# A change to a kernel

A Trainium2 kernel in raw Bass. Each change is traced through the code before it is run; then its result is given, and at the end why.

## The inputs

From the reference program:

~~~python
kernel_name = 'mk_macaron_d1_jaxref_r4_edfe48'
_drawn_inputs = setup_inputs
def setup_inputs(seed: int=0):
    np.random.seed(seed)
    _w = jnp.asarray
    def _L0_attn_setup():
        import jax, jax.numpy as jnp
        import numpy as np
        B, T, D = (2, 512, 256)
        H = 16
        HD = D // H
        WINDOW = 128
        N_GLOBAL = 1
        SCALE = 1.0 / np.sqrt(HD)
        def _attend_mask(T):
            idx = jnp.arange(T)
            dist = jnp.abs(idx[:, None] - idx[None, :])
            attend = dist <= WINDOW
            glb = idx < N_GLOBAL
            attend = attend | glb[:, None] | glb[None, :]
            return attend
        key = jax.random.key(seed)
        ks = jax.random.split(key, 5)
        scale_w = 1.0 / np.sqrt(D)
        return {'x': jax.random.normal(ks[0], (B, T, D), dtype=jnp.float32), 'Wq': jax.random.normal(ks[1], (D, D), dtype=jnp.float32) * scale_w, 'Wk': jax.random.normal(ks[2], (D, D), dtype=jnp.float32) * scale_w, 'Wv': jax.random.normal(ks[3], (D, D), dtype=jnp.float32) * scale_w, 'Wo': jax.random.normal(ks[4], (D, D), dtype=jnp.float32) * scale_w}
    _L0_attn_in = _L0_attn_setup()
    def _L0_ffn_setup():
        import jax, jax.numpy as jnp
        import numpy as np
        CAPACITY_FACTOR = 1.25
        key = jax.random.key(seed)
        ks = jax.random.split(key, 6)
        B, S, H, E = (4, 1024, 256, 8)
        scale = 1.0 / np.sqrt(H)
        return {'tokens': jax.random.normal(ks[0], (B, S, H), dtype=jnp.float32), 'gate_w': jax.random.normal(ks[1], (E, H), dtype=jnp.float32) * scale, 'w1': jax.random.normal(ks[2], (E, H, H), dtype=jnp.float32) * scale, 'b1': jax.random.normal(ks[3], (E, H), dtype=jnp.float32) * 0.01, 'w2': jax.random.normal(ks[4], (E, H, H), dtype=jnp.float32) * scale, 'b2': jax.random.normal(ks[5], (E, H), dtype=jnp.float32) * 0.01}
    _L0_ffn_in = _L0_ffn_setup()
    _d = {'L0_attn_x': _L0_attn_in['x'], 'L0_attn_Wq': _L0_attn_in['Wq'], 'L0_attn_Wk': _L0_attn_in['Wk'], 'L0_attn_Wv': _L0_attn_in['Wv'], 'L0_attn_Wo': _L0_attn_in['Wo'], 'L0_ffn_gate_w': _L0_ffn_in['gate_w'], 'L0_ffn_w1': _L0_ffn_in['w1'], 'L0_ffn_b1': _L0_ffn_in['b1'], 'L0_ffn_w2': _L0_ffn_in['w2'], 'L0_ffn_b2': _L0_ffn_in['b2']}
    _x0 = _d['L0_attn_x']
    _d['L0_attn_x'] = jax.random.normal(jax.random.fold_in(jax.random.key(seed), 1), (4, 2048, 256), dtype=_x0.dtype)
    del _x0
    return _d
def setup_inputs(seed=0):
    import zlib
    import numpy as np
    out = dict(_drawn_inputs(seed))
    spreads = {}
    factors = {}
    for name, (base, spread) in spreads.items():
        noise = np.random.default_rng([zlib.crc32(name.encode()), seed]).standard_normal(out[name].shape)
        drawn = base * np.exp(spread * noise) if base else spread * noise
        out[name] = jnp.asarray(drawn.astype(out[name].dtype))
    for name, factor in factors.items():
        out[name] = (out[name] * factor).astype(out[name].dtype)
    return out
~~~

## The kernel

This version passes the check below. Parts that the changes do not touch are left out, as marked.

~~~python
import concourse.bass as bass
from concourse import mybir
from contextlib import ExitStack
FP32 = mybir.dt.float32
BF16 = mybir.dt.bfloat16
I32 = mybir.dt.int32
ALU = mybir.AluOpType
ACT = mybir.ActivationFunctionType
AX = mybir.AxisListType
B, T, D = 4, 2048, 256
H, HD = 16, 16
E = 8
# ... lines 13 to 15 left out
LOGIT_SCALE = 0.25
WINDOW = 128
P = 128
NT = T // P
KC = D // P
HG = 4
NG = H // HG
SP = 32
# ... lines 24 to 29 stand in the diff
C_IDENT = 0
C_BAND = C_IDENT + P
C_PICK = C_BAND + 3 * WIN
C_DIAG = C_PICK + NG * SP
C_RANK = C_DIAG + H * VW
C_END = C_RANK + E
def build(nc, x, wqk, wback, wv, wo, gate, w1, b1, w2, b2, consts, x1, out):
    ctx = ExitStack()
    with ctx:
        def sb(name, shape, dt=FP32):
            return ctx.enter_context(nc.sbuf_tensor(name, shape, dt))
        q_stack = [sb(f"q_stack{i}", [P, HG, T], BF16) for i in range(2)]
        k_stack = [sb(f"k_stack{i}", [P, HG, T + 2 * WINDOW], BF16) for i in range(2)]
        xnT = sb("xnT", [P, KC, T])
        v_sb = sb("v_sb", [P, NT, H * VW + SP - VW])
# ... lines 45 to 51 stand in the diff
        wv_sb = sb("wv_sb", [P, KC, D])
        wo_sb = sb("wo_sb", [P, KC, D])
        gate_sb = sb("gate_sb", [P, KC, SP])
        con = sb("con", [P, C_END])
        ones = sb("ones", [P, P])
        neg_half = sb("neg_half", [P, 4])
        v0_all = sb("v0_all", [P, H * VW])
        o_raw = sb("o_raw", [P, 4 * P])
# ... lines 60 to 62 left out
        s0T = sb("s0T", [P, NT, H])
        row_max = sb("row_max", [P, NG, HG, NT])
        p0_arg = sb("p0_arg", [P, NT, HG])
        p0 = sb("p0", [P, NG, NT, HG])
        neg_max = [sb(f"neg_max{i}", [NT * HG, P], BF16) for i in range(3)]
        neg_rest = sb("neg_rest", [NT * HG, P])
        logits = sb("logits", [P, B * NT, E])
        stats = sb("stats", [P, 4, 6])
        mean_var = sb("mean_var", [P, NT, 2])
# ... lines 72 to 84 stand in the diff
        sg_arg = probs_flat[:, 3584:3840].rearrange("p (m h) -> p m h", h=H)
        masked_o0 = probs_flat[:, 3840:3840 + H * VW]
        o0_row = probs_flat[0:1, 4112:4112 + H * VW]
        pgT = probs_flat[:, 4400:4400 + NT * SP].rearrange("p (m c) -> p m c", c=SP)
        uw = probs_flat[:, 4912:4912 + KC * SP].rearrange("p (k c) -> p k c", k=KC)
# ... lines 90 to 93 left out
        pick = con[:, C_PICK:C_PICK + NG * SP].rearrange("p (g c) -> p g c", g=NG)
        diag = con[:, C_DIAG:C_DIAG + H * VW]
        rank = con[:, C_RANK:C_RANK + E]
        v_heads = v_sb[:, :, 0:H * VW].rearrange("p t (h c) -> p t h c", c=VW)
        bank = [ctx.enter_context(nc.psum_tensor(f"bank{i}", [P, 512], FP32)) for i in range(2)]
# ... lines 99 to 104 stand in the diff
                 "proj_in_psum", "proj_in_sbuf", "proj_psum", "x2_ready", "stored",
                 "pe_step", "dve_step", "act_step", "pool_step",
                 "misc_full", "misc_free", "piece1_ready", "piece2_ready", "piece3_ready", "slots_ready",
                 "stack00", "stack01", "stack10", "stack11", "a_full", "a_free",
# ... lines 109 to 114 left out
        S = sems
        def reset():
            nc.all_engine_barrier(sems_to_clear=range(min(nums), max(nums) + 1))
        with nc.Block() as block:
            @block.sync
            def _(sp):
                for dst, src in ((con[:, :], consts), (wqk_sb[:, :, :, :], wqk), (wback_sb[:, :, :], wback),
                                 (wv_sb[:, :, :], wv), (wo_sb[:, :, :], wo), (gate_sb[:, :, 0:E], gate)):
                    sp.dma_start(dst, src).then_inc(S["consts_in"], 16)
                sp.wait_ge(S["consts_in"], 6 * 16)
# ... lines 125 to 130 left out
        def norm_block(ntiles, load=None, gate_to=None, values=False, project=False, store=None):
            chunks = ntiles // 4
            pairs = ntiles // 2
            with nc.Block() as block:
                @block.sync
                def _(sp):
                    if load:
                        load(sp)
                    if store:
                        for c in range(chunks):
                            sp.wait_ge(S["x2_ready"], 2 * c + 2)
                            sp.dma_start(store(c), x_b[:, 4 * c:4 * c + 4, :]).then_inc(S["stored"], 16)
# ... lines 143 to 151 stand in the diff
                            dve.wait_ge(S["xnT_psum"], 2 * c - 2)
                        for t in range(4 * c, 4 * c + 4):
                            dve.tensor_scalar(xn[:, t % 8, :], x_b[:, t, :], mean_var[:, t, 0:1],
                                              rstd[:, t:t + 1], ALU.subtract, ALU.mult)\
# ... lines 156 to 163 left out
                    for c in range(chunks):
                        if project:
                            dve.wait_ge(S[f"x_in{c}"], 16)
                            for u in (2 * c, 2 * c + 1):
                                dve.wait_ge(S["proj_psum"], u + 1)
                                dve.tensor_tensor(
                                    x_b[:, 2 * u:2 * u + 2, :],
                                    s_banks[:, 2 + u % 2, :].rearrange("p (t d) -> p t d", t=2),
                                    x_b[:, 2 * u:2 * u + 2, :], ALU.add).then_inc(S["x2_ready"], 1)
# ... lines 173 to 177 left out
                        for t in range(4 * c, 4 * c + 4):
                            dve.bn_stats(stats[:, t % 4, :], x_b[:, t, :]).then_inc(S["stats_ready"], 1)
# ... lines 180 to 200 left out
                def _(pool):
                    for c in range(chunks):
                        pool.wait_ge(S["moments_ready"], 4 * c + 4)
                        pool.tensor_scalar(var_eps[:, 4 * c:4 * c + 4], mean_var[:, 4 * c:4 * c + 4, 1],
                                           EPS, None, ALU.add).then_inc(S["eps_added"], 1)
# ... lines 206 to 209 left out
                def _(act):
                    def take_attnT(u):
# ... lines 212 to 214 left out
                        act.activation(attnT[:, u % 2, :, :],
                                       s_banks[:, u % 2, :].rearrange("p (k n) -> p k n", k=KC),
                                       ACT.Copy).then_inc(S["proj_in_sbuf"], 1)
                    def take_xnT(u):
                        act.wait_ge(S["xnT_psum"], u + 1)
                        act.activation(xnT[:, :, 2 * P * u:2 * P * (u + 1)],
                                       bank[u % 2][:, :].rearrange("p (k n) -> p k n", k=KC),
                                       ACT.Copy).then_inc(S["xnT_ready"], 1)
# ... lines 223 to 228 left out
                            take_xnT(2 * c - 3)
                    if gate_to is not None:
                        act.wait_ge(S["gate_psum"], 1)
                        act.activation(strip_rows, misc[:, :], ACT.Copy).then_inc(S["gate_rows"], 1)
# ... lines 233 to 240 stand in the diff
                            for i in range(2):
                                last = pe.transpose(s_banks[:, u % 2, k * 2 * P + i * P:k * 2 * P + (i + 1) * P],
                                                    attn[:, 2 * u + i, k * P:(k + 1) * P], ident)
                        last.then_inc(S["proj_in_psum"], 1)
                    def project_out(u):
# ... lines 246 to 248 left out
                        for i in range(2):
                            for k in range(KC):
                                last = pe.matmul(s_banks[:, 2 + u % 2, i * D:(i + 1) * D],
                                                 attnT[:, u % 2, k, i * P:(i + 1) * P], wo_sb[:, k, :],
                                                 start=(k == 0), stop=(k == KC - 1))
                        last.then_inc(S["proj_psum"], 1)
                    def transpose_pair(u):
# ... lines 256 to 258 left out
                        for k in range(KC):
                            for i in range(2):
                                last = pe.transpose(bank[u % 2][:, k * 2 * P + i * P:k * 2 * P + (i + 1) * P],
                                                    xn[:, (2 * u + i) % 8, k * P:(k + 1) * P], ident)
                        last.then_inc(S["xnT_psum"], 1)
                    def values_pair(u):
# ... lines 265 to 267 left out
                        for i in range(2):
                            for k in range(KC):
                                last = pe.matmul(s_banks[:, u % 2, i * D:(i + 1) * D],
# ... lines 271 to 286 left out
                    if gate_to is not None:
                        pe.wait_ge(S["xnT_ready"], pairs)
                        for k in range(KC):
                            for g in range(4):
                                last = pe.matmul(misc[SP * g:SP * (g + 1), :], gate_sb[:, k, :],
# ... lines 292 to 297 left out
                        for c in range(4):
                            last = pe.transpose(s_banks[:, 3, P * c:P * (c + 1)],
# ... lines 300 to 364 left out
        def experts(src, dst):
# ... lines 366 to 375 left out
            with nc.Fori(0, N // 512) as c:
                norm_block(4, load=lambda sp: sp.dma_start(x_b[:, 0:4, :], chunk_of(src, c))
                           .then_inc(S["x_in0"], 16))
                with nc.Fori(0, E) as e:
                    kept = nc.values_load(flags[0:1, bass.ds(e, 1)], min_val=0, max_val=1)
                    with nc.If(kept != 0):
                        with nc.Block() as block:
# ... lines 383 to 390 left out
                            def _(pe):
                                pe.wait_ge(S["consts_in"], 64)
                                for f in range(KC):
                                    for k in range(KC):
                                        last = pe.matmul(bank[f][:, :], w1_sb[:, k, f * P:(f + 1) * P],
# ... lines 396 to 431 left out
        def first_token_block():
            with nc.Block() as block:
                @block.tensor
                def _(pe):
                    for g in range(NG):
                        for k in range(KC):
                            last = pe.matmul(bank[0][:, g:g + 1], wqk_sb[:, g, k, :], xnT[:, k, 0:1],
# ... lines 439 to 444 left out
                    for k in range(KC):
                        for g in range(NG):
                            last = pe.matmul(bank[1][:, k * SP:(k + 1) * SP], wback_sb[:, g, k * P:(k + 1) * P],
# ... lines 448 to 450 left out
                    for k in range(KC):
                        for g in range(4):
                            last = pe.matmul(misc[SP * g:SP * (g + 1), :], uw[:, k, :],
# ... lines 454 to 457 left out
                    for c in range(4):
                        last = pe.transpose(s_banks[:, 0, P * c:P * (c + 1)],
# ... lines 460 to 468 left out
                    for m in range(NT):
                        s = m // 4
                        tile = 4 * (m % 4) + m // 4
                        last = pe.matmul(s_banks[SP * s:SP * (s + 1), 1, 0:H * VW], pgT[:, m, :],
# ... lines 473 to 490 left out
                def _(dve):
                    dve.wait_ge(S["pe_step"], 1)
                    for g in range(NG):
                        dve.tensor_scalar(first_scaled[:, g, :], pick[:, g, :], bank[0][:, g:g + 1], None,
                                          ALU.mult).then_inc(S["dve_step"], 1)
                    dve.wait_ge(S["pe_step"], 3)
                    dve.tensor_copy(uw[:, :, :], bank[1][:, 0:KC * SP].rearrange("p (k c) -> p k c", k=KC))\
                       .then_inc(S["dve_step"], 1)
                    dve.wait_ge(S["act_step"], 1)
                    dve.tensor_reduce(small[:, 0:1], strip_rows, AX.X, ALU.max)\
                       .then_inc(S["dve_step"], 1)
                    dve.wait_ge(S["pe_step"], 5)
                    cols = s_banks[:, 0, :].rearrange("p (c g e) -> p c g e", c=4, g=4)
                    dve.tensor_copy(s0T[:, :, :].rearrange("p (g c) h -> p g c h", g=4),
                                    cols.rearrange("p c g e -> p g c e")[:, :, :, H:2 * H])\
                       .then_inc(S["dve_step"], 1)
                    dve.wait_ge(S["pe_step"], 6)
                    dve.tensor_reduce(small[0:1, 32:32 + SP],
                                      bank[0][0:1, 128:256].rearrange("p (g e) -> p e g", g=4),
                                      AX.X, ALU.max).then_inc(S["dve_step"], 1)
                    dve.wait_ge(S["pe_step"], 7)
                    dve.tensor_copy(small[:, 8:8 + H], bank[1][:, 256:256 + H])\
                       .then_inc(S["dve_step"], 1)
                    dve.wait_ge(S["dve_step"], NG + 5)
                    dve.tensor_tensor(sg_arg,
                                      s_banks[:, 0, :].rearrange("p (m e) -> p m e", m=NT)[:, :, 0:H],
                                      small[:, 8:8 + H].unsqueeze(1).to_broadcast([P, NT, H]),
                                      ALU.subtract).then_inc(S["dve_step"], 1)
                    dve.tensor_copy(v0_all[:, :], o_bank[:, 0:H * VW])
                    dve.wait_ge(S["pe_step"], 8)
                    dve.tensor_tensor(masked_o0, s_banks[:, 1, 0:H * VW], diag, ALU.mult)\
                       .then_inc(S["dve_step"], 1)
                    dve.wait_ge(S["pe_step"], 9)
                    dve.tensor_copy(o0_row, s_banks[0:1, 2, 0:H * VW])\
                       .then_inc(S["dve_step"], 1)
                    dve.wait_ge(S["dve_step"], NG + 8)
# ... lines 527 to 562 stand in the diff
        MAX_STACKED = 16 * 3
        def stack_sem(g, half):
            return S[f"stack{g % 2}{half}"]
        def stacked(g):
            return 16 * STACK_DMAS * (g // 2 + 1)
        def band_block():
            with nc.Block() as block:
                @block.sync
                def _(sp):
# ... lines 572 to 583 stand in the diff
                    for k in range(STEPS):
                        for kind, n in events(k):
                            if kind == "MAX":
                                sp.wait_ge(S["max_piece"], 3 * n + 3)
                                for i in range(3):
                                    sp.dma_start(q_stack[n % 2][KROWS + i:KROWS + i + 1, :, :], neg_max[i][:, :])\
                                      .then_inc(S["max_stacked"], 16)
# ... lines 591 to 597 stand in the diff
                    used = [0]
                    def misc_bank():
# ... lines 600 to 630 stand in the diff
                                pe.wait_ge(S["a_free"], NT * HG * (n + 1))
                                misc_bank()
                                pe.transpose(misc[0:NT * HG, 0:P],
# ... lines 634 to 653 stand in the diff
                                if n % 4 == 0 and n:
                                    pe.wait_ge(S["o_copied"], n // 4)
                                keys = [j for j in (i - 1, i, i + 1) if 0 <= j < NT]
                                for j in keys:
                                    for h in range(HG):
                                        head = HG * g + h
                                        last = pe.matmul(
                                            o_bank[SP * h:SP * (h + 1), P * (i % 4):P * (i % 4 + 1)],
                                            v_sb[:, j, VW * head:VW * head + SP],
# ... lines 663 to 669 stand in the diff
                                    last = pe.transpose(misc[:, P * i:P * (i + 1)], o_raw[:, P * i:P * (i + 1)],
                                                        ident)
                                last.then_inc(S["misc_full"], 1)
# ... lines 673 to 678 stand in the diff
                            act.wait_ge(stack_sem(g - 1, c // 2), stacked(g - 1))
                        act.wait_ge(S["misc_full"], used[0])
                        act.activation(piece[c // 2][:, 0, 512 * (c % 2):512 * (c % 2 + 1)], misc[:, :], ACT.Copy)\
                           .then_inc(S["piece1_ready"], 1)
                    for c in range(4):
# ... lines 684 to 690 stand in the diff
                                act.wait_ge(S["p0_arg_ready"], n + 1)
# ... lines 692 to 714 stand in the diff
                        n = 4 * g + c
                        if g >= 1:
# ... lines 717 to 734 stand in the diff
                                                       base=0, pattern=[[0, HG], [1, P]],
                                                       channel_multiplier=-1).then_inc(S["band_ready"], 1)
                                if j < NT - 1:
                                    part = probs[:, j % 4, :, 2 * P:3 * P]
# ... lines 739 to 745 stand in the diff
                                    pool.wait_ge(S["o_added"], n)
                                pool.tensor_tensor(
                                    glob_term[:, :, :, :],
                                    v0_all[:, VW * HG * g:VW * HG * (g + 1)]
                                    .rearrange("p (o h c) -> p o h c", o=1, c=VW).to_broadcast([P, 4, HG, VW]),
                                    p0[:, g, 4 * quartet:4 * quartet + 4, :].unsqueeze(3)
                                    .to_broadcast([P, 4, HG, VW]), ALU.mult).then_inc(S["glob_ready"], 1)
                @block.vector
                def _(dve):
                    used = [0]
                    def split(g, c):
                        n = 4 * g + c
                        used[0] += 1
                        half = piece[c // 2]
                        cols = slice(512 * (c % 2), 512 * (c % 2 + 1))
                        dve.wait_ge(S["piece1_ready"], n + 1)
                        if n >= 2:
                            dve.wait_ge(S["piece3_ready"], n - 1)
                        dve.tensor_tensor(rest[:, c % 2, :], misc[:, :], half[:, 0, cols], ALU.subtract)\
                           .then_inc(S["misc_free"], 1)
# ... lines 766 to 800 stand in the diff
                            elif kind == "MAX":
                                used[0] += 1
                                if n:
                                    dve.wait_ge(S["max_stacked"], MAX_STACKED * n)
                                    dve.wait_ge(S["p0_ready"], n)
                                dve.wait_ge(S["misc_full"], used[0])
                                turned = misc[0:NT * HG, 0:P]
                                dve.tensor_scalar(neg_max[0][:, :], turned, -1.0, None, ALU.mult)\
                                   .then_inc(S["max_piece"], 1)
                                dve.wait_ge(S["a_free"], NT * HG * (n + 1))
# ... lines 811 to 821 left out
                                dve.wait_ge(S["misc_free"], used[0])
                                dve.tensor_copy(neg_max[1][:, :], neg_rest[:, :]).then_inc(S["max_piece"], 1)
                                dve.wait_ge(S["max_piece"], 3 * n + 2)
                                dve.tensor_tensor(neg_max[2][:, :], neg_rest[:, :], neg_max[1][:, :],
                                                  ALU.subtract).then_inc(S["max_piece"], 1)
                            elif kind == "OUT":
                                g, quartet = divmod(n, 4)
                                used[0] += 1
                                dve.wait_ge(S["misc_full"], used[0])
                                dve.wait_ge(S["glob_ready"], n + 1)
                                if n:
                                    dve.wait_ge(S["attn_ready"], n)
# ... lines 834 to 839 left out
                                dve.reciprocal(recip[:, :, :], o_add[:, :, :, HD]).then_inc(S["misc_free"], 1)
                                dve.wait_ge(S["misc_free"], used[0])
                                dve.tensor_tensor(
                                    attn[:, 4 * quartet:4 * quartet + 4, HG * HD * g:HG * HD * (g + 1)]
                                    .rearrange("p t (h c) -> p t h c", c=HD),
# ... lines 845 to 850 stand in the diff
        first_any = route()
        with nc.If(first_any != 0):
            experts(x, x1)
        with nc.Block() as block:
            @block.gpsimd
            def _(pool):
                for s in range(2):
                    pool.memset(q_stack[s][KROWS:P, :, :], 0.0).then_inc(S["pool_step"], 1)
                    pool.memset(k_stack[s][KROWS:P, :, :], 0.0).then_inc(S["pool_step"], 1)
                    pool.memset(k_stack[s][0:KROWS, :, 0:WINDOW], 0.0).then_inc(S["pool_step"], 1)
                    pool.memset(k_stack[s][0:KROWS, :, WINDOW + T:], 0.0).then_inc(S["pool_step"], 1)
                pool.wait_ge(S["pool_step"], 8)
                pool.memset(k_stack[0][KROWS:KROWS + 3, :, :], 1.0).then_inc(S["pool_step"], 1)
                pool.memset(k_stack[1][KROWS:KROWS + 3, :, :], 1.0).then_inc(S["pool_step"], 1)
# ... lines 865 to 881 left out
def constants():
# ... lines 883 to 895 left out
    for p in range(P):
        for g in range(NG):
            half, row = divmod(p, HG * HD)
# ... lines 899 to 938 left out
~~~

## The check

Each version is built for the chip and then run in the instruction-level simulator with its race detector on. The run must end, and the outputs must be finite and agree with the reference within bounds. A version can fail by a data race, a semaphore race, a deadlock, NaN or inf, wrong values, a read of memory that it has not written, or a refusal by the build. The simulator fills memory that was never written with NaN and refuses most reads of bytes that still belong to an earlier tile.

## Change 1, to the kernel above

~~~diff
--- before.py
+++ after.py
@@ -24,6 +24,8 @@
 VW = HD + 1
 WIN = 2 * WINDOW + SP
 TERMS = 6
+SLOTS = TERMS + 1
+SLOT_PIECE2, SLOT_PIECE3 = 2, 5
 KROWS = HD * TERMS
 HALF = T // 2
 MASKED = -1.0e30
@@ -45,7 +47,7 @@
         probs = sb("probs", [P, 4, HG, 3 * P])
         attn = sb("attn", [P, NT, D])
         x_b = sb("x_b", [P, NT, D])
-        piece0 = sb("piece0", [P, TERMS, HALF], BF16)
+        piece0 = sb("piece0", [P, SLOTS, HALF], BF16)
         rest = sb("rest", [P, 2, 512])
         wqk_sb = sb("wqk_sb", [P, NG, KC, P])
         wback_sb = sb("wback_sb", [P, NG, D])
@@ -72,13 +74,12 @@
         var_eps = sb("var_eps", [P, NT])
         rstd = sb("rstd", [P, NT])
         small = sb("small", [P, 64])
-        junk = sb("junk", [P, 2, WIN], BF16)
-        o0_norm = sb("o0_norm", [1, H, HD])
         flags = sb("flags", [1, E + 1], I32)
         probs_flat = probs[:, :, :, :].rearrange("p a h n -> p (a h n)")
         attn_flat = attn[:, :, :].rearrange("p t d -> p (t d)")
         piece = [piece0[:, :, :], x_b[:, :, :].rearrange("p t d -> p (t d)").bitcast(BF16)
-                 [:, 0:TERMS * HALF].rearrange("p (s n) -> p s n", s=TERMS)]
+                 [:, 0:SLOTS * HALF].rearrange("p (s n) -> p s n", s=SLOTS)]
+        o0_norm = x_b[0:1, NT - 1, :].rearrange("p (h c) -> p h c", c=HD)
         xn = probs_flat[:, 0:8 * D].rearrange("p (t d) -> p t d", t=8)
         attnT = probs_flat[:, 2048:3072].rearrange("p (s k n) -> p s k n", s=2, k=KC)
         strip_rows = probs_flat[:, 3072:3584]
@@ -99,6 +100,8 @@
         s_banks = ctx.enter_context(nc.psum_tensor("s_banks", [P, 4, 512], FP32))
         o_bank = ctx.enter_context(nc.psum_tensor("o_bank", [P, 512], FP32))
         misc = ctx.enter_context(nc.psum_tensor("misc", [P, 512], FP32))
+        a_ring = [bank[0], bank[1], s_banks[:, 3, :]]
+        S_RING = 3
         names = ["x_in0", "x_in1", "x_in2", "x_in3", "consts_in", "filled", "stats_ready", "moments_ready",
                  "eps_added", "rstd_ready", "xn_ready", "xnT_psum", "xnT_ready", "v_psum", "v_ready",
                  "gate_psum", "gate_rows", "gate_cols", "logits_ready",
@@ -143,9 +146,6 @@
                         sp.wait_ge(S["stored"], 16 * chunks)
                 @block.vector
                 def _(dve):
-                    if project:
-                        dve.tensor_copy(attn[0:1, 0, :], o0_norm[0:1, :, :].rearrange("p h c -> p (h c)"))\
-                           .then_inc(S["dve_step"], 1)
                     def normalise(c):
                         dve.wait_ge(S["rstd_ready"], c + 1)
                         if c >= 2:
@@ -233,8 +233,6 @@
                 @block.tensor
                 def _(pe):
                     def project_pair(u):
-                        if u == 0:
-                            pe.wait_ge(S["dve_step"], 1)
                         if u >= 2:
                             pe.wait_ge(S["proj_in_sbuf"], u - 1)
                         for k in range(KC):
@@ -527,36 +525,57 @@
                     heads = o0_row.rearrange("p (h c) -> p h c", c=VW)
                     dve.reciprocal(small[0:1, 48:48 + H], heads[:, :, HD]).then_inc(S["dve_step"], 1)
                     dve.wait_ge(S["dve_step"], NG + 9)
-                    dve.tensor_tensor(o0_norm[0:1, :, :], heads[:, :, 0:HD],
+                    dve.tensor_tensor(o0_norm, heads[:, :, 0:HD],
                                       small[0:1, 48:48 + H].unsqueeze(2).to_broadcast([1, H, HD]), ALU.mult)
             reset()
         A_STEPS = NG * NT
-        LAG_B, LAG_PV, LAG_OUT = NT + 3, NT + 5, NT + 6
+        LAG_B, LAG_PV, LAG_OUT = NT + 3, NT + 6, NT + 7
         STEPS = A_STEPS + LAG_OUT + 1
-        QK_AT = {3: 0, 6: 1, 9: 2, 12: 3}
-        SLOTS_AT = {8: 0, 14: 1}
+        QK_AT = {3: 0, 7: 1, 11: 2, 15: 3}
+        SLOTS_AT = {9: (0, (0, 1)), 10: (0, (2, 3)), 17: (1, (0, 1)), 18: (1, (2, 3))}
         def band_count(n):
             g, j = divmod(n, NT)
             return g * (2 * NT - 2) + min(1 + 2 * j, 2 * NT - 2)
+        def next_groups(k, at):
+            return [g for g in range(1, NG) if k - NT * (g - 1) == at]
         def events(k):
-            if k < A_STEPS:
-                yield "A", k
-                g, t = divmod(k, NT)
-                if g + 1 < NG and t in QK_AT:
-                    yield "QK", (g + 1, QK_AT[t])
-                if g + 1 < NG and t in SLOTS_AT:
-                    yield "SLOTS", (g + 1, SLOTS_AT[t])
-            if 1 <= k <= A_STEPS and k % NT == 0:
-                yield "MAX", k // NT - 1
+            a, b = k < A_STEPS, 0 <= k - LAG_B < A_STEPS
+            turn = 0 <= k - LAG_OUT < A_STEPS and (k - LAG_OUT) % 4 == 3
+            quartet = (k - LAG_OUT) // 4
             for half, at in enumerate((12, 19)):
-                if k >= at and (k - at) % NT == 0 and (k - at) // NT + 1 < NG:
-                    yield "STACK", ((k - at) // NT + 1, half)
-            if 0 <= k - LAG_B < A_STEPS:
-                yield "B", k - LAG_B
-            if 0 <= k - LAG_PV < A_STEPS:
-                yield "PV", k - LAG_PV
-            if 0 <= k - LAG_OUT < A_STEPS and (k - LAG_OUT) % 4 == 3:
-                yield "OUT", (k - LAG_OUT) // 4
+                for g in next_groups(k, at):
+                    yield "STACK", (g, half)
+            for h in range(HG):
+                if a:
+                    yield "A", (k, h)
+                if h == 0:
+                    if 0 <= k - LAG_PV < A_STEPS:
+                        yield "PV", k - LAG_PV
+                    if turn:
+                        yield "TURN", quartet
+                    for at, c in QK_AT.items():
+                        for g in next_groups(k, at + 1):
+                            yield "PIECE1", (g, c)
+                    if k > NT and k % NT == 1 and k <= A_STEPS + 1:
+                        yield "MAX", k // NT - 1
+                if b:
+                    yield "B", (k - LAG_B, h)
+                if h == 1 and turn:
+                    yield "OUT", quartet
+                if h >= 2:
+                    for at, c in QK_AT.items():
+                        for g in next_groups(k, at):
+                            yield "QK", (g, c, h - 2)
+            if b:
+                yield "CUT", k - LAG_B
+            if 0 <= k + 1 - LAG_OUT < A_STEPS and (k + 1 - LAG_OUT) % 4 == 3:
+                yield "GLOB", (k + 1 - LAG_OUT) // 4
+            for at, c in QK_AT.items():
+                for g in next_groups(k, at + 1):
+                    yield "SPLIT", (g, c)
+            for at, (half, copies) in SLOTS_AT.items():
+                for g in next_groups(k, at):
+                    yield "SLOTS", (g, half, copies)
         def window(j):
             return (P if j == 0 else 0), (2 * P if j == NT - 1 else 3 * P)
         STACK_DMAS = 2 * HG
@@ -572,12 +591,13 @@
                     def stack(g, half):
                         q_cols = slice(half * HALF, (half + 1) * HALF)
                         k_cols = slice(WINDOW + half * HALF, WINDOW + (half + 1) * HALF)
-                        sp.wait_ge(S["slots_ready"], 7 * (2 * g + half + 1))
+                        sp.wait_ge(S["slots_ready"], 4 * (2 * g + half + 1))
+                        sp.wait_ge(S["piece3_ready"], 2 * (2 * g + half + 1))
                         for h in range(HG):
                             sp.dma_start(q_stack[g % 2][0:KROWS, h, q_cols],
-                                         piece[half][HD * h:HD * (h + 1), :, :]).then_inc(stack_sem(g, half), 16)
+                                         piece[half][HD * h:HD * (h + 1), 0:TERMS, :]).then_inc(stack_sem(g, half), 16)
                             sp.dma_start(k_stack[g % 2][0:KROWS, h, k_cols],
-                                         piece[half][HD * (HG + h):HD * (HG + h + 1), :, :])\
+                                         piece[half][HD * (HG + h):HD * (HG + h + 1), 1:SLOTS, :])\
                               .then_inc(stack_sem(g, half), 16)
                     for half in range(2):
                         stack(0, half)
@@ -591,7 +611,7 @@
                             elif kind == "STACK":
                                 g, half = n
                                 if g >= 2:
-                                    sp.wait_ge(S["b_full"], 2 * (NT * (g - 2) + (NT if half else 9)))
+                                    sp.wait_ge(S["b_full"], HG * (NT * (g - 2) + (NT if half else 9)))
                                 stack(g, half)
                 @block.tensor
                 def _(pe):
@@ -600,31 +620,33 @@
                         if used[0]:
                             pe.wait_ge(S["misc_free"], used[0])
                         used[0] += 1
-                    def qk(g, c):
-                        misc_bank()
+                    def qk(g, c, k):
+                        if k == 0:
+                            misc_bank()
+                        product = pe.matmul(misc[:, :], wqk_sb[:, g, k, :], xnT[:, k, 512 * c:512 * (c + 1)],
+                                            start=(k == 0), stop=(k == KC - 1))
+                        if k == KC - 1:
+                            product.then_inc(S["misc_full"], 1)
+                    for c in range(4):
                         for k in range(KC):
-                            last = pe.matmul(misc[:, :], wqk_sb[:, g, k, :], xnT[:, k, 512 * c:512 * (c + 1)],
-                                             start=(k == 0), stop=(k == KC - 1))
-                        last.then_inc(S["misc_full"], 1)
-                    for c in range(4):
-                        qk(0, c)
+                            qk(0, c, k)
                     for k in range(STEPS):
                         for kind, n in events(k):
                             if kind == "A":
+                                n, h = n
                                 g, t = divmod(n, NT)
-                                if t == 0 or t == 7:
+                                if h == 0 and (t == 0 or t == 7):
                                     pe.wait_ge(stack_sem(g, int(t == 7)), stacked(g))
-                                for h in range(HG):
-                                    i = HG * n + h
-                                    if i >= 2:
-                                        pe.wait_ge(S["a_free"], i - 1)
-                                    for s in range(4):
-                                        q = P * t + SP * s
-                                        last = pe.matmul(bank[i % 2][SP * s:SP * (s + 1), 0:WIN],
-                                                         q_stack[g % 2][0:KROWS, h, q:q + SP],
-                                                         k_stack[g % 2][0:KROWS, h, q:q + WIN],
-                                                         start=True, stop=True)
-                                    last.then_inc(S["a_full"], 1)
+                                i = HG * n + h
+                                if i >= len(a_ring):
+                                    pe.wait_ge(S["a_free"], i - len(a_ring) + 1)
+                                for s in range(4):
+                                    q = P * t + SP * s
+                                    last = pe.matmul(a_ring[i % len(a_ring)][SP * s:SP * (s + 1), 0:WIN],
+                                                     q_stack[g % 2][0:KROWS, h, q:q + SP],
+                                                     k_stack[g % 2][0:KROWS, h, q:q + WIN],
+                                                     start=True, stop=True)
+                                last.then_inc(S["a_full"], 1)
                             elif kind == "QK":
                                 qk(*n)
                             elif kind == "MAX":
@@ -634,20 +656,18 @@
                                              row_max[:, n, :, :].rearrange("p h t -> p (h t)"), ident)\
                                   .then_inc(S["misc_full"], 1)
                             elif kind == "B":
+                                n, h = n
                                 g, j = divmod(n, NT)
                                 c0, c1 = window(j)
-                                if j == 0:
+                                if j == 0 and h == 0:
                                     pe.wait_ge(S["max_stacked"], MAX_STACKED * (g + 1))
-                                for hp in range(2):
-                                    i = 2 * n + hp
-                                    if i >= 2:
-                                        pe.wait_ge(S["exp_ready"], i - 1)
-                                    for h in (2 * hp, 2 * hp + 1):
-                                        last = pe.matmul(s_banks[:, 2 * (i % 2) + h % 2, c0:c1],
-                                                         k_stack[g % 2][:, h, WINDOW + P * j:WINDOW + P * (j + 1)],
-                                                         q_stack[g % 2][:, h, P * (j - 1) + c0:P * (j - 1) + c1],
-                                                         start=True, stop=True)
-                                    last.then_inc(S["b_full"], 1)
+                                i = HG * n + h
+                                if i >= S_RING:
+                                    pe.wait_ge(S["exp_ready"], i - S_RING + 1)
+                                pe.matmul(s_banks[:, i % S_RING, c0:c1],
+                                          k_stack[g % 2][:, h, WINDOW + P * j:WINDOW + P * (j + 1)],
+                                          q_stack[g % 2][:, h, P * (j - 1) + c0:P * (j - 1) + c1],
+                                          start=True, stop=True).then_inc(S["b_full"], 1)
                             elif kind == "PV":
                                 g, i = divmod(n, NT)
                                 pe.wait_ge(S["band_ready"], band_count(min(n + 1, NT * g + NT - 1)))
@@ -663,7 +683,7 @@
                                             probs[:, j % 4, h, P * (i - j + 1):P * (i - j + 2)],
                                             start=(j == keys[0]), stop=(j == keys[-1]))
                                 last.then_inc(S["pv_done"], 1)
-                            elif kind == "OUT":
+                            elif kind == "TURN":
                                 pe.wait_ge(S["o_copied"], n + 1)
                                 misc_bank()
                                 for i in range(4):
@@ -673,6 +693,14 @@
                 @block.scalar
                 def _(act):
                     used = [0]
+                    turned = [0]
+                    def copy_out(k, h):
+                        n = k - LAG_PV
+                        if h == 1 and 0 <= n < A_STEPS and n % 4 == 3:
+                            act.wait_ge(S["pv_done"], n + 1)
+                            if n >= 4:
+                                act.wait_ge(S["misc_full"], turned[0])
+                            act.activation(o_raw[:, :], o_bank[:, :], ACT.Copy).then_inc(S["o_copied"], 1)
                     def piece1(g, c):
                         used[0] += 1
                         if g >= 1:
@@ -684,7 +712,7 @@
                         piece1(0, c)
                     for k in range(STEPS):
                         for kind, n in events(k):
-                            if kind == "QK":
+                            if kind == "PIECE1":
                                 piece1(*n)
                             elif kind == "MAX":
                                 used[0] += 1
@@ -692,23 +720,19 @@
                                 act.activation(p0[:, n, :, :], p0_arg[:, :, :], ACT.Exp,
                                                scale=LOGIT_SCALE).then_inc(S["p0_ready"], 1)
                             elif kind == "B":
+                                n, h = n
                                 g, j = divmod(n, NT)
                                 c0, c1 = window(j)
-                                if n >= 4:
+                                if n >= 4 and h == 0:
                                     act.wait_ge(S["pv_done"], n - 2)
-                                for hp in range(2):
-                                    i = 2 * n + hp
-                                    act.wait_ge(S["b_full"], i + 1)
-                                    act.activation(probs[:, j % 4, 2 * hp:2 * hp + 2, c0:c1],
-                                                   s_banks[:, 2 * (i % 2):2 * (i % 2) + 2, c0:c1],
-                                                   ACT.Exp, scale=LOGIT_SCALE).then_inc(S["exp_ready"], 1)
-                            elif kind == "PV" and n % 4 == 3:
-                                act.wait_ge(S["pv_done"], n + 1)
-                                if n >= 4:
-                                    act.wait_ge(S["misc_full"], used[0])
-                                act.activation(o_raw[:, :], o_bank[:, :], ACT.Copy).then_inc(S["o_copied"], 1)
-                            elif kind == "OUT":
+                                i = HG * n + h
+                                act.wait_ge(S["b_full"], i + 1)
+                                act.activation(probs[:, j % 4, h, c0:c1], s_banks[:, i % S_RING, c0:c1],
+                                               ACT.Exp, scale=LOGIT_SCALE).then_inc(S["exp_ready"], 1)
+                                copy_out(k, h)
+                            elif kind == "TURN":
                                 used[0] += 1
+                                turned[0] = used[0]
                 @block.gpsimd
                 def _(pool):
                     def piece3(g, c):
@@ -717,18 +741,18 @@
                             pool.wait_ge(stack_sem(g - 1, c // 2), stacked(g - 1))
                         pool.wait_ge(S["piece2_ready"], n + 1)
                         cols = slice(512 * (c % 2), 512 * (c % 2 + 1))
-                        pool.tensor_tensor(piece[c // 2][:, 4, cols], rest[:, c % 2, :],
-                                           piece[c // 2][:, 3, cols], ALU.subtract)\
+                        pool.tensor_tensor(piece[c // 2][:, SLOT_PIECE3, cols], rest[:, c % 2, :],
+                                           piece[c // 2][:, SLOT_PIECE2, cols], ALU.subtract)\
                             .then_inc(S["piece3_ready"], 1)
                     for c in range(4):
                         piece3(0, c)
                     for k in range(STEPS):
                         for kind, n in events(k):
-                            if kind == "QK":
+                            if kind == "SPLIT":
                                 piece3(*n)
-                            elif kind == "B":
+                            elif kind == "CUT":
                                 g, j = divmod(n, NT)
-                                pool.wait_ge(S["exp_ready"], 2 * n + 2)
+                                pool.wait_ge(S["exp_ready"], HG * (n + 1))
                                 if j > 0:
                                     part = probs[:, j % 4, :, 0:P]
                                     pool.affine_select(out=part, in_=part, compare_op=ALU.is_ge, fill=0.0,
@@ -739,7 +763,7 @@
                                     pool.affine_select(out=part, in_=part, compare_op=ALU.is_ge, fill=0.0,
                                                        base=0, pattern=[[0, HG], [-1, P]],
                                                        channel_multiplier=1).then_inc(S["band_ready"], 1)
-                            elif kind == "OUT":
+                            elif kind == "GLOB":
                                 g, quartet = divmod(n, 4)
                                 pool.wait_ge(S["p0_ready"], g + 1)
                                 if n:
@@ -766,35 +790,31 @@
                         if g >= 1:
                             dve.wait_ge(stack_sem(g - 1, c // 2), stacked(g - 1))
                         dve.wait_ge(S["misc_free"], used[0])
-                        dve.tensor_copy(half[:, 3, cols], rest[:, c % 2, :]).then_inc(S["piece2_ready"], 1)
-                    def fill_slots(g, half):
+                        dve.tensor_copy(half[:, SLOT_PIECE2, cols], rest[:, c % 2, :]).then_inc(S["piece2_ready"], 1)
+                    def fill_slots(g, half, copies):
                         n = 2 * g + half
-                        buf = piece[half]
-                        q_rows, k_rows = slice(0, P // 2), slice(P // 2, P)
                         dve.wait_ge(S["piece2_ready"], 2 * n + 2)
-                        dve.wait_ge(S["piece3_ready"], 2 * n + 2)
-                        for rows, to, frm in ((q_rows, 5, 4), (q_rows, 1, 0), (k_rows, 2, 0), (k_rows, 5, 0),
-                                              (q_rows, 2, 3), (k_rows, 1, 3)):
-                            dve.tensor_copy(buf[rows, to, :], buf[rows, frm, :]).then_inc(S["slots_ready"], 1)
-                        dve.wait_ge(S["slots_ready"], 7 * n + 1)
-                        dve.tensor_copy(buf[q_rows, 4, :], buf[q_rows, 0, :]).then_inc(S["slots_ready"], 1)
+                        for i in copies:
+                            to, frm = ((1, 0), (4, 0), (6, 0), (3, SLOT_PIECE2))[i]
+                            dve.tensor_copy(piece[half][:, to, :], piece[half][:, frm, :])\
+                               .then_inc(S["slots_ready"], 1)
                     for c in range(4):
                         split(0, c)
                         if c % 2:
-                            fill_slots(0, c // 2)
+                            fill_slots(0, c // 2, range(4))
                     for k in range(STEPS):
                         for kind, n in events(k):
                             if kind == "A":
+                                n, h = n
                                 g, t = divmod(n, NT)
                                 mask = band[0 if t == 0 else 2 if t == NT - 1 else 1]
-                                for h in range(HG):
-                                    i = HG * n + h
-                                    dve.wait_ge(S["a_full"], i + 1)
-                                    dve.tensor_tensor_reduce(
-                                        out=junk[:, i % 2, :], in0=bank[i % 2][:, 0:WIN], in1=mask, scale=1.0,
-                                        scalar=s0T[:, t, HG * g + h:HG * g + h + 1], op0=ALU.add, op1=ALU.max,
-                                        accum_out=row_max[:, g, h, t:t + 1]).then_inc(S["a_free"], 1)
-                            elif kind == "QK":
+                                i = HG * n + h
+                                dve.wait_ge(S["a_full"], i + 1)
+                                dve.tensor_tensor_reduce(
+                                    out=a_ring[i % len(a_ring)][:, 0:WIN], in0=a_ring[i % len(a_ring)][:, 0:WIN], in1=mask,
+                                    scale=1.0, scalar=s0T[:, t, HG * g + h:HG * g + h + 1], op0=ALU.add,
+                                    op1=ALU.max, accum_out=row_max[:, g, h, t:t + 1]).then_inc(S["a_free"], 1)
+                            elif kind == "SPLIT":
                                 split(*n)
                             elif kind == "SLOTS":
                                 fill_slots(*n)
@@ -845,6 +865,8 @@
                                     o_add[:, :, :, 0:HD],
                                     recip[:, :, :].unsqueeze(3).to_broadcast([P, 4, HG, HD]), ALU.mult)\
                                    .then_inc(S["attn_ready"], 1)
+                    dve.wait_ge(S["attn_ready"], A_STEPS // 4)
+                    dve.tensor_copy(attn[0:1, 0, :], o0_norm.rearrange("p h c -> p (h c)"))
             reset()
         with nc.Fori(0, B) as b:
             norm_block(NT, load=load_batch(x, b), gate_to=lambda: logits[:, bass.ds(b * NT, NT), :])
~~~

### Trace

1. The diff in order.
 - Constants: `SLOTS` = 7, `SLOT_PIECE2` = 2, `SLOT_PIECE3` = 5.
 - `piece0` grows to seven slots, `piece[1]` covers more of `x_b`, `junk` goes, and `o0_norm` becomes a view of `x_b`.
 - PSUM: `a_ring` takes bank0, bank1 and `s_banks` bank 3. `S_RING` = 3 takes `s_banks` 0 to 2.
 - norm_block loses the copy of `o0_norm` into `attn` and its `dve_step` wait. That copy moves to the end of the band block.
 - `events` is rewritten per head, with TURN, PIECE1, SPLIT, CUT and GLOB. `LAG_PV` = 22, `LAG_OUT` = 23.
 - SP: new slot counts, a `piece3_ready` wait, and `b_full` scaled by HG.
 - PE: qk split in two, one A and one B matmul set per head, OUT renamed TURN.
 - ACT: PIECE1, one exp per head, and the `o_bank` copy moved into `copy_out`.
 - Pool: SPLIT, CUT, GLOB. DVE: four slot copies, in-place A reduction, final copy.

2. Space. `piece0` adds 1024 x 2 = 2048 bytes per partition. `junk` frees 2 x 288 x 2 = 1152 and `o0_norm` frees 256 x 4 = 1024. The net is 128 bytes less.

3. Does `o0_norm` survive in `x_b`? `piece[1]` covers 7 x 1024 bf16, which is fp32 columns 0 to 3583 of 4096. `x_b[0:1, NT - 1, :]` is columns 3840 to 4095. The two are disjoint. The first-token block writes it and `reset()` has a barrier before the band block reads it. The copy to `attn` waits `attn_ready` >= 64 // 4 = 16, and the OUT events can give 16. The next load of `x_b` lies behind the closing `reset()`. The overwrite is excluded by addresses and barriers.

4. Slot contents. ACT writes slot 0 = p1, and DVE writes slot 2 = p2. Pool writes slot 5 = p3. The copies give 1, 4, 6 = p1 and 3 = p2. Q takes slots 0 to 5: p1 p1 p2 p2 p1 p3. K takes 1 to 6: p1 p2 p2 p1 p3 p1. The products are 11, 12, 22, 21, 13 and 31, the six needed. SP waits 4 copies per half and two piece3 writes per half: for g = 0, half = 0 that is 4 and 2, for g = 3, half = 1 it is 32 and 16. Reuse of a piece buffer follows the `stack_sem(g - 1, ...)` waits in piece1, split and piece3.

5. Could the users of `misc` get out of step? QK falls on k = 3 mod 4 and PIECE1/SPLIT on 0 mod 4. MAX is on k = 1 mod 16, and TURN/OUT on (k - 23) % 4 == 3, so k = 2 mod 4. PE takes the bank in order QK, MAX, TURN. ACT counts PIECE1, MAX, TURN; DVE counts SPLIT, MAX, OUT. A TURN never shares a step with MAX, so DVE taking MAX at h = 0 and OUT at h = 1 does no harm. The counts agree.

6. A ring: i = 0, 1, 2 use the three entries, and i = 3 waits `a_free` >= 1. For i = 255 it waits 253, the release of i = 252, which is the same entry. The reduction writes FP32 back to PSUM, a dtype which the Trainium skill's PSUM page allows for VectorE, and only one tensor input is in PSUM (`band` masks are taken from SBUF constants, as the skipped definition is not changed). B ring: i = 3 waits `exp_ready` >= 1, and i = 255 waits 253. The ring banks 0 to 2 and A's bank 3 do not meet.

7. `probs` reuse. At step k, B is on tile k - 19 and overwrites the slot of k - 23. ACT waits `pv_done` >= k - 21, so PV k - 22, the last reader, is done. At k = 40 the wait is 19, and PV 18 reads tiles 17 to 19. PE issues that PV before B of the same step. The wait covers it.

8. q/k stack reuse at g = 2, half 0: `b_full` >= 4 x 9 = 36, so tiles 0 to 8 are done. Tile 9 first reads q column 8 x 128 = 1024, outside half 0. Half 1 waits 64. Both cover their readers.

9. The `o_bank` copy. The removed ACT branch was `elif kind == "PV" and n % 4 == 3`, reached for every PV event. The new call `copy_out(k, h)` stands as the last line of ACT's `elif kind == "B":` branch. Its guard is `h == 1 and 0 <= n < A_STEPS and n % 4 == 3` with `n = k - LAG_PV`. Is there a B event at every step where the guard holds?
 - First: n = 3, k = 25. B is on tile 6. The call happens and `o_copied` becomes 1.
 - Middle: n = 31, k = 53. B is on tile 34, and `o_copied` becomes 8. The wait on `misc_full` uses `turned[0]`, set by TURN 6 at k = 50.
 - n = 59, k = 81: B is on tile 62. `o_copied` becomes 15.
 - Last: n = 63, k = 85. `b` is `0 <= k - LAG_B < A_STEPS`, with `LAG_B` = 19, so 66 < 64 is false. No B event is yielded; the last is at k = 82. `copy_out` is not called.

10. Does another line make the sixteenth copy? The ACT loop in the diff runs from B straight to `elif kind == "TURN":`, which only updates `used` and `turned`, and then to `@block.gpsimd`. No epilogue follows. The only `o_copied` increment in the printed code is in `copy_out`.

11. Who waits for it? `events` yields TURN with quartet 15 when k - 23 = 63, so k = 86, and STEPS = 64 + 23 + 1 = 88 includes it. PE runs `pe.wait_ge(S["o_copied"], n + 1)` with n = 15, a wait for 16 on a semaphore that stops at 15. PE stops there. DVE's OUT 15 waits for the `misc_full` of that TURN, so `attn_ready` stays at 15 and the final copy's wait for 16 is also unmet. ACT has finished its stream, and nobody can raise the value. This holds on every schedule and in the first batch.

12. Remaining places. GLOB for n = 0 is at k = 25 and needs `p0_ready` >= 1 from MAX at k = 17, which is met. CUT waits `exp_ready` >= 4(n + 1), matching one increment per head. Neither gives an earlier failure.

13. Weighing. The rings, slots, aliases and misc order hold in the printed lines. The missing sixteenth `o_bank` copy is certain, since the PV lag runs three steps past the last B event. Forecast: the band block hangs at TURN 15, with PE waiting for `o_copied` 16.

Verdict before the run: it deadlocks (chance of passing: 3 in 100).

### Result

The version deadlocked.

~~~text
DeadlockException: Deadlock detected!
simulate(): machine quiescent with 5 timeline(s) still parked — deadlock:
  Core 0: ACT waits for PL, PL waits for ACT.
  The program has branches, so an instruction said to be still to come may never run.
  Core 0: ACT is stuck at I-5935 (EventSemaphore, just after kernel.py:730): barrier_Pool_Activation_PE_DVE_SP_release (Sem97) is 0 and must be >= 1. PL I-1133 (EventSemaphore, just before kernel.py:120) adds 4 on each pass of its loop, and PL is stuck in that loop at I-5943; 15 more instructions would add to it.
  Core 0: PL is stuck at I-5943 (EventSemaphore, just after kernel.py:771): barrier_Pool_Activation_PE_DVE_SP_gather (Sem96) is 2 and must be >= 4. ACT I-1123 (Drain, just after kernel.py:220) adds 1 on each pass of its loop, and ACT is stuck in that loop at I-5935; 63 more instructions would add to it.
  Core 0: SP is stuck at I-5941 (EventSemaphore, just after kernel.py:609): barrier_Pool_Activation_PE_DVE_SP_release (Sem97) is 0 and must be >= 1. PL I-1133 (EventSemaphore, just before kernel.py:120) adds 4 on each pass of its loop, and PL is stuck in that loop at I-5943; 15 more instructions would add to it.
  Core 0: DVE is stuck at I-5921 (EventSemaphore, just before kernel.py:854): misc_full (Sem128) is 35 and must be >= 36. PE I-1378 (Matmult, kernel.py:626) adds 1 on each pass of its loop, and PE is stuck in that loop at I-4140; 35 more instructions would add to it.
  ... the rest is left out
~~~

## Trying a fix

Steps 9 to 11 found it. DVE's unmet wait, `misc_full` 35 against 36, is the missing TURN 15; ACT already stands at the closing barrier. PE's own line is cut. A repair must call `copy_out` at k = 85 without depending on B.

~~~diff
--- before.py
+++ after.py
@@ -561,4 +561,6 @@
                 if b:
                     yield "B", (k - LAG_B, h)
+                if h == 1:
+                    yield "COPY", (k, h)
                 if h == 1 and turn:
                     yield "OUT", quartet
@@ -730,5 +732,6 @@
                                 act.activation(probs[:, j % 4, h, c0:c1], s_banks[:, i % S_RING, c0:c1],
                                                ACT.Exp, scale=LOGIT_SCALE).then_inc(S["exp_ready"], 1)
-                                copy_out(k, h)
+                            elif kind == "COPY":
+                                copy_out(*n)
                             elif kind == "TURN":
                                 used[0] += 1
~~~

COPY comes at h = 1 of all 88 steps, and the kept guard selects 16 copies, the last at k = 85. Its `misc_full` wait uses TURN 14 from k = 82, so `o_copied` reaches 16 before TURN 15. Earlier copies keep their place after the exp, and the other printed branches ignore COPY. The risk is in what the hang hid: OUT 15, the final row copy, the projection and the values of every batch. Chance of passing: 88 in 100.

The patched version passed the check.

The run confirms that the sixteenth `o_copied` closes the hang and that the work it hid (OUT 15, the final row copy, the projection) ends with values in bounds; it was not run on a chip. The patch cures the fault. No wait is added, and per-head issue, the rings and the earlier copies' places stay as the change set them. A branch under `"PV"` for n = 63 would also serve.

## Why change 1 failed

A wait for at least 16 needs increments issued that add up to 16, here sixteen of 1; the rule comes from the code, where `copy_out` holds the only printed increment of `o_copied`. Before the change the copy hung on the PV event itself, so its lag could not outrun its host. A chip would hang as well, as the Trainium skill's "Debugging Trainium Hangs" lists unsatisfiable semaphore waits; not run.

The trace in hindsight. The forecast of a deadlock was right, and by the real cause. Step 9 decided it by testing the guard at k = 85 against B's range; steps 10 and 11 closed it by finding no other `o_copied` increment and following PE's TURN 15 to DVE. Step 3's remark that the OUT events can give `attn_ready` 16 was false for this version: OUT 15 cannot finish, and step 11 has the right value, 15. Step 6 took the `band` masks to be in SBUF on left-out lines. The patched version's pass supports the ring, slot and alias findings in the simulator.

To carry over. When work with one lag is moved into the handler of an event with a shorter lag, run the last trips by hand: check that the host event is still yielded at the final step where the moved guard holds, and that the increments reach the last wait.
